# A change to a kernel

A Trainium2 kernel in raw Bass. Each change is traced through the code before it is run; then its result is given, and at the end why.

## The inputs

From the reference program:

~~~python
kernel_name = 'mk_conv_seq_d4_conv_nhwc384_r4_cfc780'
~~~

The reference program's inputs, by name, type and shape:

~~~text
x: float32 [16, 56, 56, 96]
L0_conv_mask_matrix: float32 [1024, 1, 49, 49]
L0_conv_norm1_scale: float32 [96]
L0_conv_norm1_bias: float32 [96]
L0_conv_qkv_w: float32 [96, 288]
L0_conv_qkv_b: float32 [288]
L0_conv_rel_bias_table: float32 [169, 12]
L0_conv_proj_w: float32 [96, 96]
L0_conv_proj_b: float32 [96]
L0_conv_norm2_scale: float32 [96]
L0_conv_norm2_bias: float32 [96]
L0_conv_mlp_w1: float32 [96, 384]
L0_conv_mlp_b1: float32 [384]
L0_conv_mlp_w2: float32 [384, 96]
L0_conv_mlp_b2: float32 [96]
L1_conv_norm1_w: float32 [96]
L1_conv_norm1_b: float32 [96]
L1_conv_qkv_w: float32 [96, 288]
L1_conv_qkv_b: float32 [288]
L1_conv_rel_bias_table: float32 [169, 12]
L1_conv_proj_w: float32 [96, 96]
L1_conv_proj_b: float32 [96]
L1_conv_norm2_w: float32 [96]
L1_conv_norm2_b: float32 [96]
L1_conv_mlp_w1: float32 [96, 384]
L1_conv_mlp_b1: float32 [384]
L1_conv_mlp_w2: float32 [384, 96]
L1_conv_mlp_b2: float32 [96]
L2_conv_norm1_w: float32 [96]
L2_conv_norm1_b: float32 [96]
L2_conv_qkv_w: float32 [288, 96]
L2_conv_qkv_b: float32 [288]
L2_conv_rel_bias_table: float32 [169, 12]
L2_conv_proj_w: float32 [96, 96]
L2_conv_proj_b: float32 [96]
L2_conv_norm2_w: float32 [96]
L2_conv_norm2_b: float32 [96]
L2_conv_fc1_w: float32 [384, 96]
L2_conv_fc1_b: float32 [384]
L2_conv_fc2_w: float32 [96, 384]
L2_conv_fc2_b: float32 [96]
L3_conv_ln1_g: float32 [96]
L3_conv_ln1_b: float32 [96]
L3_conv_qkv_w: float32 [96, 288]
L3_conv_qkv_b: float32 [288]
L3_conv_proj_w: float32 [96, 96]
L3_conv_proj_b: float32 [96]
L3_conv_rpb_table: float32 [169, 4]
L3_conv_ln2_g: float32 [96]
L3_conv_ln2_b: float32 [96]
L3_conv_fc1_w: float32 [96, 384]
L3_conv_fc1_b: float32 [384]
L3_conv_ln3_g: float32 [384]
L3_conv_ln3_b: float32 [384]
L3_conv_fc2_w: float32 [384, 96]
L3_conv_fc2_b: float32 [96]
~~~

## The kernel

This version passes the check below. Parts that the changes do not touch are left out, as marked.

~~~python
import numpy as np
import concourse.bass as bass
from concourse import mybir
from contextlib import ExitStack
F32 = mybir.dt.float32
ALU = mybir.AluOpType
ACT = mybir.ActivationFunctionType
AX = mybir.AxisListType
B, H, W, C = 16, 56, 56, 96
WS, SHIFT = 7, 3
N = WS * WS
NWR = H // WS
PAIRS_IMG = NWR * NWR // 2
ROW2 = 64
IMGS = 4
GROUPS = B // IMGS
NP = IMGS * PAIRS_IMG
QUAD = 4
NQ = NP // QUAD
HID = 4 * C
HC = HID // 128
LAYERS = 4
EPS = 1e-5
HEADS = [12, 12, 12, 4]
KEYROW = 4 * N
TABLE = 2 * WS - 1
P = 128
# ... lines 28 to 42 left out
class Unit:
    def __init__(self, index, count, offset=0):
        self.base, self.count, self.offset = index, count, offset
        self.static = isinstance(index, int)
    def __add__(self, d):
        return Unit(self.base, self.count, self.offset + d)
    def __sub__(self, d):
        return self + -d
    @property
    def index(self):
        return self.base + self.offset
    @property
    def done(self):
        return self.count + self.offset + 1
def constants():
# ... lines 58 to 62 left out
    half = (np.arange(2 * N) // N)[:, None]
# ... lines 64 to 83 left out
def build(nc, d, x_in, out):
    ctx = ExitStack()
    with ctx:
        def sb(name, shape):
            return ctx.enter_context(nc.sbuf_tensor(name, shape, F32))
        def sem(name):
            return ctx.enter_context(nc.semaphore(name))
        x = sb("x", [P, 2 * NP, C])
        mask0 = sb("mask0", [P, NP, N])
        mv = sb("mv", [P, NP, 2])
# ... lines 94 to 97 left out
        bst = sb("bst", [P, 2, QUAD, 6])
        agg = sb("agg", [P, 2, QUAD, 2])
# ... lines 100 to 112 left out
        gb = sb("gb", [C, LAYERS, 4])
        gb3 = sb("gb3", [P, 2, HC])
        bias = [sb(f"bias{l}", [P, 1 if l == 0 else 4, HEADS[l] * N]) for l in range(LAYERS)]
        hT = sb("hT", [C + 1, 2, 2, 2, N])
        QT = sb("QT", [P, 2, 3, 2, ROW2])
# ... lines 118 to 120 left out
        OT = sb("OT", [C + 1, 2, P])
# ... lines 122 to 124 left out
        h4 = sb("h4", [C + 1, 2, QUAD, P])
        G = sb("G", [P, 2, HC, QUAD * P])
# ... lines 127 to 132 left out
        def lend(of, rows, shape):
            flat, at = room[of]
            size = int(np.prod(shape))
            room[of][1] += size
            assert room[of][1] <= flat.shape[1]
            keys = "abcd"[:len(shape)]
            return flat[0:rows, at:at + size].rearrange(
                f"p ({' '.join(keys)}) -> p {' '.join(keys)}", **dict(zip(keys, shape)))
        S = lend("gl", P, [2, 12 * N])
        E = lend("gl", P, [2, 12 * N])
        Ot = lend("G", P, [2, C])
        xn = lend("G", P, [2, C])
        PT = lend("G", 2 * N, [2, 6, 2, N])
        Kbd = lend("G", P, [2, 2, 4, N])
        QT3 = lend("G", C, [2, 2, ROW2])
        room["G"][1] -= 2 * 2 * ROW2
        masked_bias = [lend("gl", P, [12, N]), lend("G", P, [12, N])]
        mask4 = G[:, 0, 0, 0:4 * N].rearrange("p (a b) -> p a b", a=4)
        ps = ctx.enter_context(nc.psum_tensor("ps", [P, 8, 512], F32))
        s_const = sem("const_loaded")
        s_braw = sem("bias_raw_loaded")
        s_braw0 = sem("first_bias_raw_loaded")
        s_bsec = sem("bias_raw_copied")
        s_tab = sem("bias_tables_ready")
        s_memset = sem("pads_set")
        s_x = sem("x_loaded")
        s_out = sem("x_stored")
        s_fin = sem("group_finished")
        a_xn, a_t1, a_ht, a_qkv, a_q, a_k, a_v, a_sc = (sem(n) for n in (
            "xn_ready", "xnT_done", "hT_ready", "qkv_done", "q_ready", "k_ready", "v_ready", "scores_done"))
        a_mb, a_bi, a_mx, a_sub, a_exp, a_pta, a_ptb, a_pte, a_pv = (sem(n) for n in (
            "bias_masked", "biased", "max_ready", "sub_ready", "exp_ready", "PT_first_done", "PT_second_done", "PT_ready", "pv_done"))
        a_rec, a_o, a_ot, a_ote, a_y, a_res = (sem(n) for n in (
            "recip_ready", "o_ready", "OT_done", "OT_ready", "y_done", "residual_done"))
        s_ones = sem("output_pads_set")
        s_stand = sem("waits_held")
        (x_bn, x_agg, x_mv), (a_bn, a_agg, a_mv), (m_bn, m_agg, m_mv) = (
            [sem(f"{when}_{what}") for what in ("bn_stats_done", "bn_aggr_done", "mean_var_kept")]
            for when in ("load", "attention", "mlp"))
        s_chain = sem("norm_chain")
        s_nm = sem("norm_mean_ready")
        s_avg = sem("average_done")
        s_pow = sem("image_rstd_ready")
        s_ve = sem("token_var_eps_ready")
        s_rstd = sem("token_rstd_ready")
        m_xn, m_c2, m_t, m_h, m_w1, m_g, m_w2, m_res = (sem(n) for n in (
            "mlp_xn_ready", "mlp_bias_added", "mlp_xnT_done", "mlp_hT_ready", "mlp_w1_done",
            "mlp_gelu_ready", "mlp_w2_done", "mlp_residual_done"))
        l_w1, l_g, l_bn, l_mv, l_vp, l_pow, l_n, l_t, l_e = (sem(n) for n in (
            "ln3_w1_done", "ln3_gelu_ready", "ln3_bn_done", "ln3_mean_var", "ln3_var_eps", "ln3_rstd",
            "ln3_normed", "ln3_T_done", "ln3_T_ready"))
        block = ctx.enter_context(nc.Block())
        Sps = ps[:, 0:3, 0:KEYROW]
        PTps = ps[0:2 * N, 3:5, 0:6 * N].rearrange("p b (j w q) -> p b j w q", j=3, w=2)
        Kps = ps[0:C, 5, 0:2 * N].rearrange("p (w n) -> p w n", w=2)
        Vps = ps[0:2 * N, 5, 2 * N:2 * N + 2 * C].rearrange("p (w n) -> p w n", w=2)
        T1ps = ps[0:C, 6, 0:P]
        OTps = ps[0:C, 6, P:2 * P]
        Qps = ps[0:C, 6, 2 * P:2 * P + 2 * N].rearrange("p (w n) -> p w n", w=2)
        Yps = ps[:, 7, 256:256 + C]
        LAYER_WAITS = LAYERS * NP
        RSTD_PHASES = 2 * LAYERS - 2
        def steps(eng, total, base, body, skew, unroll, full):
            for i in range(-skew, full):
                body(Unit(0, base, i), i, lambda d: 0 <= i + d < total)
            with eng.Fori(full, total - skew - unroll + 1, unroll) as r:
                n = eng.snap(base + r)
                nc.disable_value_cache = False
                for j in range(unroll):
                    body(Unit(r, n, j), j, lambda d: True)
                nc.disable_value_cache = True
            for i in range(total - skew, total + skew + 1):
                body(Unit(0, base, i), i, lambda d: 0 <= i + d < total)
        def pair_steps(eng, base, body):
            steps(eng, NP, base, body, 4, 4, 8)
        def quad_steps(eng, base, body):
            steps(eng, NQ, base, body, 2, 2, 4)
        def outputs_of(nh):
            width = 2 * (C // nh) + 2
            return ps[:, 7, 0:width * nh // 2].rearrange("p (b n) -> p b n", n=width)
        def min_unit(i, top):
            return i - (i.index - top) if i.static and i.index > top else i
        def stand(eng):
            eng.sem_inc(s_stand, 1)
        def waits(eng):
            def wait(s, p):
                if not (p.static and p.index < 0):
                    eng.wait_ge(s, p.done)
            return wait
        def runs():
            A = NWR
            for r in range(WS):
# ... lines 225 to 229 left out
                for a, row in rows:
                    for w in range(2):
                        for j in range(4):
# ... lines 233 to 236 left out
                            if w:
                                yield slice(q + cut, q + WS), a, j, row, (col + cut) % W
        def tokens(sp, g, store, s):
            dram = out if store else x_in
            rows_of = x[:, bass.ds((g % 2) * NP, NP), :].rearrange("p (a j) c -> p a j c", j=4)
            n = 0
            for q, a, j, row, col in runs():
                step = a.step or 1
                count = len(range(a.start, a.stop, step))
                far = bass.AP(dram.tensor, g * (IMGS * H * W * C) + (row * W + col) * C,
                              [[C, q.stop - q.start], [step * WS * W * C, count], [1, C]])
                near = rows_of[q, a, j, :]
                dst, src = (far, near) if store else (near, far)
                sp.dma_start(dst, src).then_inc(s, 16)
                n += 1
            return n
        def masks(sp, g):
            for m in range(IMGS):
                for w in range(2):
                    src = bass.AP(d["L0_conv_mask_matrix"].tensor,
                                  (g * IMGS + m) * (2 * PAIRS_IMG * N * N) + w * N * N,
                                  [[N, N], [2 * N * N, PAIRS_IMG], [1, N]])
                    sp.dma_start(mask0[ROW2 * w:ROW2 * w + N, m * PAIRS_IMG:(m + 1) * PAIRS_IMG, :],
                                 src).then_inc(s_x, 16)
        TOK_DMAS = len(list(runs()))
        LOADS = TOK_DMAS + 2 * IMGS
        n_const = [0]
        def stage(l):
            flat = gl[:, :, :, :].rearrange("p a b c -> p (a b c)")
            return flat[:, 12 * N * l:12 * N * l + HEADS[l] * N]
        def load_bias(eng, l, loaded):
            nh = HEADS[l]
            for r in range(WS):
                staged = stage(l)[WS * r:WS * (r + 1), :].rearrange("p (h a b) -> p h a b", h=nh, a=WS)
                for rk in range(WS):
                    src = bass.AP(d[names(l)["table"]].tensor, (r + rk) * TABLE,
                                  [[1, WS], [TABLE * TABLE, nh], [1, WS]])
                    eng.dma_start(staged[:, :, rk, :], src).then_inc(loaded, 16)
        @block.sync
        def _(sp):
            def load(dst, src):
                sp.dma_start(dst, src).then_inc(s_const, 16)
                n_const[0] += 16
            nc.disable_value_cache = True
            load(ident[:, :], d["ident"])
            load(kmask[:, :, :].rearrange("p a b -> p (a b)"), d["kmask"])
            load(vmask[:, :], d["vmask"])
            load(choose[:, :], d["choose"])
            load(vones[:, :], d["vones"])
            load(average[:, :], d["average"])
            for l in range(LAYERS):
                k = names(l)
                def row(name):
                    return d[k[name]].rearrange("(a n) -> a n", a=1)
                def col(name):
                    return d[k[name]].rearrange("(n a) -> n a", a=1)
                load(wqkv[0:C, l, :], d[k["wqkv"]])
                load(wqkv[C:C + 1, l, :], row("bqkv"))
                load(wp[0:C, l, :], d[k["wp"]])
                load(wp[C:C + 1, l, :], row("bp"))
                load(w1[0:C, l, :], d[k["w1"]])
                load(w1[C:C + 1, l, :], row("c1"))
                load(w2[:, l, :, :], d[k["w2"]].rearrange("(c p) n -> p c n", p=P))
                load(c2[:, l, :], row("c2").to_broadcast([P, C]))
                for j, n in enumerate(("g1", "b1", "g2", "b2")):
                    load(gb[:, l, j:j + 1], col(n))
            for j, n in enumerate(("L3_conv_ln3_g", "L3_conv_ln3_b")):
                for c in range(HC):
                    load(gb3[:, j, c:c + 1], d[n][P * c:P * (c + 1)].rearrange("(n a) -> n a", a=1))
            sp.wait_ge(s_memset, 2)
            tokens(sp, 0, False, s_x)
            masks(sp, 0)
            load(mask4[:, :, :].rearrange("p a b -> p (a b)"), d["mask4"])
            with sp.Fori(1, GROUPS) as g:
                sp.wait_ge(s_out, (g - 1) * (16 * TOK_DMAS))
                stand(sp)
                sp.wait_ge(s_x, g * (16 * LOADS))
                stand(sp)
                tokens(sp, g, False, s_x)
                sp.wait_ge(a_res, (g - 1) * LAYER_WAITS + NP)
                stand(sp)
                masks(sp, g)
                sp.wait_ge(s_fin, g)
                stand(sp)
                tokens(sp, g - 1, True, s_out)
            sp.wait_ge(s_fin, GROUPS)
            tokens(sp, GROUPS - 1, True, s_out)
            sp.wait_ge(s_out, GROUPS * (16 * TOK_DMAS))
            stand(sp)
        @block.gpsimd
        def _(pool):
            for t in (mask0, QT, G, gl):
                pool.memset(t[:], 0.0)
            for t in (hT, OT, h4):
                pool.memset(t[:], 1.0)
            for l in range(LAYERS):
                pool.memset(bias[l][:], 0.0)
            pool.memset(eps[:], EPS)
            pool.memset(neghalf[:], -0.5).then_inc(s_memset, 1)
# ... lines 336 to 342 left out
            with pool.Fori(0, GROUPS) as g:
                xb = pool.snap((g % 2) * NP, min_val=0, max_val=NP)
                for l in range(LAYERS):
                    base = pool.snap(g * LAYER_WAITS + l * NP)
                    mbase = pool.snap(g * (LAYERS * NQ) + l * NQ)
                    def norm(k):
                        if l == 0:
                            pool.wait_ge(s_nm, g * 2 + k + 1)
                            pool.tensor_tensor(rstd[:, 0:IMGS], vpe[:, 0:IMGS], neghalf[:, 0:IMGS],
                                               ALU.pow).then_inc(s_pow, 1)
                    def token_rstd(first, phase):
                        count = (g * RSTD_PHASES + phase) * NQ
                        count = count + first.index // QUAD if first.static else pool.snap(count + first.index // QUAD)
                        four = bass.ds(first.index, QUAD)
                        pool.tensor_tensor(rstd[:, four], mv[:, four, 1], eps[:, :], ALU.add).then_inc(s_ve, 1)
                        pool.wait_ge(s_ve, count + 1)
                        stand(pool)
                        pool.tensor_tensor(rstd[:, four], rstd[:, four], neghalf[:, :], ALU.pow).then_inc(s_rstd, 1)
# ... lines 361 to 379 left out
                    norm(1)
                    mwait = waits(pool)
                    def mlp(i, j0, on):
                        s = j0 % 2
                        if on(1):
                            p = i + 1
                            mwait(m_xn, p)
                            v = x[:, bass.ds(xb + p.index * QUAD, QUAD), :]
                            b = c2[:, l, :].unsqueeze(1).to_broadcast([P, QUAD, C])
                            pool.tensor_tensor(v, v, b, ALU.add).then_inc(m_c2, 1)
                        if l < LAYERS - 1 and on(-2):
                            mwait(m_mv, i - 2)
                            token_rstd(Unit((i - 2).index * QUAD, None), 2 * l)
                        if l == LAYERS - 1 and on(0):
                            pool.wait_ge(l_vp, g * NQ + i.index + 1)
                            pool.tensor_tensor(r3[:, s, :], vp3[:, s, :], neghalf[:, 0:QUAD],
                                               ALU.pow).then_inc(l_pow, 1)
                    quad_steps(pool, mbase, mlp)
        @block.scalar
        def _(act):
            act.wait_ge(s_memset, 2)
            load_bias(act, 0, s_braw0)
            act.wait_ge(s_const, n_const[0])
            with act.Fori(0, GROUPS) as g:
                for l in range(LAYERS):
                    base = act.snap(g * LAYER_WAITS + l * NP)
                    mbase = act.snap(g * (LAYERS * NQ) + l * NQ)
                    wait = waits(act)
                    nh = HEADS[l]
                    blocks = nh // 2
                    def attend(i, j, on):
                        t, o = j % 2, (j + 1) % 2
                        if on(-1):
                            wait(a_sub, i - 1)
                            act.activation(E[:, o, 0:nh * N], S[:, o, 0:nh * N], ACT.Exp).then_inc(a_exp, 1)
                        if on(1):
                            wait(a_qkv, i + 1)
# ... lines 417 to 433 left out
                        if on(-3):
                            if not on(2):
                                wait(a_ot, i - 3)
                            act.activation(OT[0:C, o, :], OTps, ACT.Copy).then_inc(a_ote, 1)
                        if on(2):
                            act.activation(
                                hT[0:C, t, :, :, :],
                                T1ps.rearrange("p (w q) -> p w q", w=2)[:, :, 0:N].unsqueeze(2)
                                .to_broadcast([C, 2, 2, N]),
                                ACT.Identity, bias=gb[:, l, 1:2], scale=gb[:, l, 0:1]).then_inc(a_ht, 1)
                        if on(-1) and blocks > 3:
                            wait(a_ptb, i - 1)
                            act.activation(PT[:, o, 3:6, :, :], PTps[:, 1, :, :, :], ACT.Copy).then_inc(a_pte, 1)
                    pair_steps(act, base, attend)
                    mwait = waits(act)
                    lbase = g * NQ
                    def mlp(i, j0, on):
                        s = j0 % 2
                        if on(1):
                            p, t = i + 1, (s + 1) % 2
                            mwait(m_t, p)
                            mwait(m_w1, p - 2)
                            act.activation(h4[0:C, t, :, :].rearrange("p a b -> p (a b)"),
                                           ps[0:C, t, :], ACT.Identity,
                                           bias=gb[:, l, 3:4], scale=gb[:, l, 2:3]).then_inc(m_h, 1)
                        if on(0):
                            mwait(m_w1, i)
                            mwait(m_w2, i - 2)
                            func = ACT.Gelu_apprx_tanh if l == 0 else ACT.Gelu
                            act.activation(
                                G[:, s, :, :].rearrange("p c (k q) -> p c k q", q=ROW2)[:, :, :, 0:N],
                                ps[:, 2:2 + HC, 0:2 * QUAD * N].rearrange("p c (k q) -> p c k q", q=N),
                                func).then_inc(m_g, 1)
                    def mlp3(i, j0, on):
                        s = j0 % 2
                        if on(1):
                            p, t = i + 1, (s + 1) % 2
                            mwait(m_t, p)
                            mwait(m_w1, p - 2)
                            act.activation(h4[0:C, t, :, :].rearrange("p a b -> p (a b)"),
                                           ps[0:C, 0, :], ACT.Identity,
                                           bias=gb[:, l, 3:4], scale=gb[:, l, 2:3]).then_inc(m_h, 1)
                            for j in range(QUAD):
                                act.wait_ge(l_w1, (lbase + p.index) * QUAD + j + 1)
                                if j == 0 and not (p.static and p.index < 2):
                                    act.wait_ge(l_t, lbase + p.index - 1)
                                act.activation(gl[:, t, j, :], ps[:, 1 + j % 2, 0:HID],
                                               ACT.Gelu).then_inc(l_g, 1)
                        if on(0):
                            act.wait_ge(l_t, lbase + i.index + 1)
                            mwait(m_w2, i - 2)
                            for c in range(HC):
                                last = act.activation(G[:, s, c, :], ps[:, 3 + c, :], ACT.Identity,
                                                      bias=gb3[:, 1, c:c + 1], scale=gb3[:, 0, c:c + 1])
                            last.then_inc(m_g, 1)
                    quad_steps(act, mbase, mlp3 if l == LAYERS - 1 else mlp)
        @block.tensor
        def _(pe):
            pe.wait_ge(s_const, n_const[0])
            with pe.Fori(0, GROUPS) as g:
                for l in range(LAYERS):
                    base = pe.snap(g * LAYER_WAITS + l * NP)
                    mbase = pe.snap(g * (LAYERS * NQ) + l * NQ)
                    wait = waits(pe)
                    nh = HEADS[l]
                    blocks = nh // 2
                    Ops = outputs_of(nh)
                    def norm0(k):
                        for n in range(2):
                            pe.wait_ge(s_avg, g * 8 + 4 * k + 2 * n + 1)
                            pe.matmul(ps[:, 7, 0:IMGS], average[:, :], isum[:, :],
                                      start=True, stop=True).then_inc(s_avg, 1)
                    if l == 0:
                        norm0(0)
                    def attend(i, j, on):
                        t, o = j % 2, (j + 1) % 2
                        def transposed(b):
                            return pe.matmul(
                                PTps[:, b // 3, b % 3, :, :].rearrange("p w q -> p (w q)"),
                                E[:, o, 2 * N * b:2 * N * (b + 1)], choose[:, :], start=True, stop=True)
                        def scores(k):
                            for w in range(2):
                                q = QT[:, t, k, w, :] if nh == 12 else QT3[0:C, t, w, :]
                                last = pe.matmul(Sps[ROW2 * w:ROW2 * (w + 1), k, :], q,
                                                 Kbd[0:P if nh == 12 else C, t, w, :, :].rearrange("p a b -> p (a b)"),
                                                 start=True, stop=True)
                            return last
# ... lines 521 to 545 left out
                        if on(-3):
                            wait(a_o, i - 3)
                            wait(a_q, min_unit(i + 1, NP - 1))
                            pe.transpose(OTps, Ot[:, o, :], ident[:, :]).then_inc(a_ot, 1)
                        if on(2):
# ... lines 551 to 572 left out
                    if l == 0:
                        norm0(1)
                    mwait = waits(pe)
                    lbase = g * NQ
                    def second(p, t):
                        mwait(m_g, p)
                        mwait(m_res, p - 2)
                        for j in range(QUAD):
                            for c in range(HC):
                                last = pe.matmul(ps[:, 6 + t, C * j:C * (j + 1)],
                                                 G[:, t, c, P * j:P * (j + 1)], w2[:, l, c, :],
                                                 start=(c == 0), stop=(c == HC - 1))
                        last.then_inc(m_w2, 1)
                    def first(p, t, bank):
                        mwait(m_xn, p)
                        for j in range(QUAD):
                            last = pe.transpose(ps[0:C, bank, P * j:P * (j + 1)], xn4[:, t, j, :], ident[:, :])
                        last.then_inc(m_t, 1)
                    def mlp(i, j0, on):
                        s = j0 % 2
                        o = (s + 1) % 2
                        if on(1):
                            mwait(m_h, i - 1)
                            first(i + 1, o, o)
                        if on(0):
                            mwait(m_h, i)
                            mwait(m_g, i - 1)
                            for c in range(HC):
                                last = pe.matmul(
                                    ps[:, 2 + c, 0:2 * QUAD * N].rearrange("p (k q) -> p k q", q=N),
                                    w1[:, l, P * c:P * (c + 1)],
                                    h4[:, s, :, :].rearrange("p a (w q) -> p (a w) q", q=ROW2)[:, :, 0:N],
                                    start=True, stop=True)
                            last.then_inc(m_w1, 1)
                        if on(-1):
                            second(i - 1, o)
                    def mlp3(i, j0, on):
                        s = j0 % 2
                        o = (s + 1) % 2
                        if on(1):
                            p = i + 1
                            mwait(m_h, p - 1)
                            first(p, o, 0)
                            mwait(m_h, p)
                            for j in range(QUAD):
                                k = (lbase + p.index) * QUAD + j
                                if not (p.static and p.index * QUAD + j < 2):
                                    pe.wait_ge(l_g, k - 1)
                                last = pe.matmul(ps[:, 1 + j % 2, 0:HID], h4[:, o, j, :], w1[:, l, :],
                                                 start=True, stop=True).then_inc(l_w1, 1)
                            pe.wait_ge(l_w1, (lbase + p.index + 1) * QUAD)
                            pe.sem_inc(m_w1, 1)
                        if on(0):
                            pe.wait_ge(l_n, lbase + i.index + 1)
                            mwait(m_g, i - 1)
                            for j in range(QUAD):
                                for c in range(HC):
                                    last = pe.transpose(ps[:, 3 + c, P * j:P * (j + 1)],
                                                        gl[:, s, j, P * c:P * (c + 1)], ident[:, :])
                            last.then_inc(l_t, 1)
                        if on(-1):
                            second(i - 1, o)
                    quad_steps(pe, mbase, mlp3 if l == LAYERS - 1 else mlp)
        @block.vector
        def _(dve):
            dve.memset(x[:], 0.0).then_inc(s_memset, 1)
            dve.wait_ge(s_memset, 2)
            dve.wait_ge(s_const, n_const[0])
            for t in range(4):
                dve.tensor_copy(Vbd[:, t, :, :, 16:18].rearrange("p a b n -> p (a b) n"),
                                vones[:, :].unsqueeze(1).to_broadcast([2 * N, 12, 2]))
            dve.wait_ge(s_braw, 16 * (LAYERS - 1) * WS * WS)
            dve.wait_ge(s_braw0, 16 * WS * WS)
            dve.wait_ge(s_bsec, 16 * LAYERS)
            for l in range(LAYERS):
                nh = HEADS[l]
                for v in range(1 if l == 0 else 4):
                    for w in range(2):
                        r = slice(ROW2 * w, ROW2 * w + N)
                        dst = bias[l][r, v, :].rearrange("p (h k) -> p h k", k=N)
                        src = stage(l)[r, :].rearrange("p (h k) -> p h k", k=N)[:, :, ::-1]
                        if l == 0:
                            last = dve.tensor_copy(dst, src)
                        else:
                            last = dve.tensor_tensor(dst, src, mask4[r, v, :].unsqueeze(1).to_broadcast([N, nh, N]),
                                                     ALU.add)
                last.then_inc(s_tab, 1)
            dve.wait_ge(s_tab, LAYERS)
            with dve.Fori(0, GROUPS) as g:
                xb = dve.snap((g % 2) * NP, min_val=0, max_val=NP)
                dve.wait_ge(s_x, (g + 1) * (16 * LOADS))
                stand(dve)
                def stats(u, at, n, t, bn):
                    stand(dve)
                    for j in range(n):
                        last = dve.bn_stats(bst[:, t, j, :], x[:, xb + (at + j), :])
                    last.then_inc(bn, 1)
                def aggregate(u, n, t, bn, ag):
                    dve.wait_ge(bn, u.done)
                    stand(dve)
                    for j in range(n):
                        last = dve.bn_aggr(agg[:, t, j, :], bst[:, t, j, :])
                    last.then_inc(ag, 1)
                def keep(u, at, n, t, ag, kept):
                    dve.wait_ge(ag, u.done)
                    dve.tensor_copy(mv[:, bass.ds(at, n), :], agg[:, t, 0:n, :]).then_inc(kept, 1)
                def all_stats(u, at, n, t, bn, ag, kept):
                    stats(u, at, n, t, bn)
                    aggregate(u, n, t, bn, ag)
                    keep(u, at, n, t, ag, kept)
                def load_stats(i, j, on):
                    if on(0):
                        stats(i, i.index * QUAD, QUAD, j % 2, x_bn)
                    if on(-1):
                        aggregate(i - 1, QUAD, (j + 1) % 2, x_bn, x_agg)
                        keep(i - 1, (i - 1).index * QUAD, QUAD, (j + 1) % 2, x_agg, x_mv)
                steps(dve, NQ, g * NQ, load_stats, 2, 2, 2)
                for l in range(LAYERS):
                    base = dve.snap(g * LAYER_WAITS + l * NP)
                    mbase = dve.snap(g * (LAYERS * NQ) + l * NQ)
                    wait = waits(dve)
                    nh = HEADS[l]
                    kind = 0 if nh == 12 else 1
                    blocks = nh // 2
                    n = nh * N
                    dh = C // nh
                    def norm(k):
                        if l > 0:
                            dve.wait_ge(s_rstd, (g * RSTD_PHASES + 2 * l - 1 + k) * NQ)
                            stand(dve)
                            return
                        if k:
                            dve.wait_ge(a_mv, base + NP)
                        else:
                            dve.wait_ge(x_mv, (g + 1) * NQ)
                        done = g * 2 + k
                        chain = g * 8 + 4 * k
                        means = mv[:, :, 0].rearrange("p (i a) -> p i a", i=IMGS)
                        dev = vpe[:, :].rearrange("p (i a) -> p i a", i=IMGS)
                        imb = imean[:, :].unsqueeze(2).to_broadcast([P, IMGS, PAIRS_IMG])
                        ch = g * 12 + 6 * k
                        dve.reduce_sum(isum[:, :], means, axis=AX.X).then_inc(s_avg, 1)
                        dve.wait_ge(s_avg, chain + 2)
                        dve.tensor_copy(imean[:, :], ps[:, 7, 0:IMGS]).then_inc(s_chain, 1)
                        dve.wait_ge(s_chain, ch + 1)
                        dve.tensor_tensor(dev, means, imb, ALU.subtract).then_inc(s_chain, 1)
                        dve.wait_ge(s_chain, ch + 2)
                        dve.tensor_tensor(vpe[:, :], vpe[:, :], vpe[:, :], ALU.mult).then_inc(s_chain, 1)
                        dve.wait_ge(s_chain, ch + 3)
                        dve.tensor_tensor(vpe[:, :], vpe[:, :], mv[:, :, 1], ALU.add).then_inc(s_chain, 1)
                        dve.wait_ge(s_chain, ch + 4)
                        dve.reduce_sum(isum[:, :], dev, axis=AX.X).then_inc(s_avg, 1)
                        dve.wait_ge(s_avg, chain + 4)
                        dve.tensor_scalar(vpe[:, 0:IMGS], ps[:, 7, 0:IMGS], EPS, None, ALU.add).then_inc(s_nm, 1)
                        dve.tensor_copy(means, imb).then_inc(s_chain, 1)
                        dve.wait_ge(s_pow, done + 1)
                        dve.tensor_copy(dev, rstd[:, 0:IMGS].unsqueeze(2).to_broadcast([P, IMGS, PAIRS_IMG])
                                        ).then_inc(s_chain, 1)
# ... lines 731 to 733 left out
                    def normed(dst, p):
                        return dve.tensor_scalar(dst, x[:, xb + p, :], mv[:, p, 0:1], scale[:, bass.ds(p, 1)],
                                                 ALU.subtract, ALU.mult)
                    norm(0)
                    Ops = outputs_of(nh)
                    if nh == 4:
                        dve.tensor_copy(Vbd3[:, :, :, :, 48:50].rearrange("p s t w n -> p (s t w) n"),
                                        vones[:, :].unsqueeze(1).to_broadcast([2 * N, 16, 2]))
                    dve.memset(ps[:, 7, 0:256], 1.0).then_inc(s_ones, 1)
                    dve.wait_ge(s_ones, g * LAYERS + l + 1)
                    low = [None]
                    def attend(i, j, on):
# ... lines 746 to 749 left out
                        if on(-4):
                            wait(a_y, r)
                            dve.tensor_tensor(x[:, xb + r.index, :], Yps, x[:, xb + r.index, :], ALU.add).then_inc(a_res, 1)
                        if l > 0 and on(0) and j % 4 == 0:
                            low[0] = 2 * (((i.index // 4) % NWR + 1) // NWR)
                            if not i.static:
                                low[0] = dve.snap(low[0], min_val=0, max_val=2)
                        if on(0):
                            if l == 0:
                                b = masked_bias[t].rearrange("p h k -> p (h k)")
                                dve.wait_ge(a_mb, g * NP + i.index + 1)
                                if not i.static:
                                    stand(dve)
                            else:
                                b = bias[l][:, bass.ds(low[0], 2), :][:, (j % 4) // 3, :]
                            dst, scores = S[:, t, 0:n], Sps[:, 0, :]
                            if nh == 12:
                                b, dst, scores = (b.rearrange("p (g n) -> p g n", g=3),
                                                  dst.rearrange("p (g n) -> p g n", g=3), Sps)
                            wait(a_sc, i)
                            dve.tensor_tensor(dst, scores, b, ALU.add).then_inc(a_bi, 1)
                        if on(-4):
                            wait(a_res, r)
                            stats(r, r.index, 1, t, a_bn)
                        if on(-3):
                            wait(a_pv, i - 3)
                            dve.reciprocal(rec[:, 0:nh].rearrange("p (t a) -> p t a", a=2),
                                           Ops[:, :, 2 * dh:2 * dh + 2]).then_inc(a_rec, 1)
                        if on(-4):
                            aggregate(r, 1, t, a_bn, a_agg)
                        if on(-3):
                            wait(a_rec, i - 3)
                            dve.tensor_tensor(
                                Ot[:, o, :].rearrange("p (t a n) -> p t a n", t=blocks, a=2),
                                Ops[:, :, 0:2 * dh].rearrange("p t (a n) -> p t a n", a=2),
                                rec[:, 0:nh].rearrange("p (t a) -> p t a", a=2).unsqueeze(3)
# ... lines 786 to 790 left out
                        if on(1):
                            wait(a_qkv, i + 1)
                            dve.tensor_tensor(
                                Kbd[0:C, o, :, :, :], Kps.unsqueeze(2).to_broadcast([C, 2, 4, N]),
                                kmask[:, kind, :].unsqueeze(1).unsqueeze(3).to_broadcast([C, 2, 4, N]),
                                ALU.mult).then_inc(a_k, 1)
                            vb, vm = (Vbd, vmask[:, 0:16]) if nh == 12 else (Vbd3, vmask[:, 16:64])
                            dve.tensor_tensor(
                                vb[:, u, :, :, 0:2 * dh].rearrange("p t w n -> p w t n"),
                                Vps.rearrange("p w (t n) -> p w t n", t=blocks),
                                vm.unsqueeze(1).unsqueeze(1).to_broadcast([2 * N, 2, blocks, 2 * dh]),
                                ALU.mult).then_inc(a_v, 1)
                        if on(-4):
                            keep(r, r.index, 1, t, a_agg, a_mv)
                    pair_steps(dve, base, attend)
                    norm(1)
                    mwait = waits(dve)
                    lbase = dve.snap(g * NQ)
                    last_layer = l == LAYERS - 1
                    def mlp(i, j0, on):
                        s = j0 % 2
                        o = (s + 1) % 2
                        if last_layer and on(0):
                            dve.wait_ge(l_pow, lbase + i.index + 1)
                            for j in range(QUAD):
                                last = dve.tensor_scalar(gl[:, s, j, :], gl[:, s, j, :], mv3[:, s, j, 0:1],
                                                         r3[:, s, j:j + 1], ALU.subtract, ALU.mult)
                            last.then_inc(l_n, 1)
                        if on(2):
                            p = i + 2
                            mwait(m_t, p - 2)
                            for j in range(QUAD):
                                last = normed(xn4[:, s, j, :], p.index * QUAD + j)
                            last.then_inc(m_xn, 1)
                        if last_layer and on(1):
                            p = i + 1
                            for j in range(QUAD):
                                dve.wait_ge(l_g, (lbase + p.index) * QUAD + j + 1)
                                last = dve.bn_stats(bst[:, o, j, :], gl[:, o, j, :])
                            last.then_inc(l_bn, 1)
                            dve.wait_ge(l_bn, lbase + p.index + 1)
                            stand(dve)
                            for j in range(QUAD):
                                last = dve.bn_aggr(mv3[:, o, j, :], bst[:, o, j, :])
                            last.then_inc(l_mv, 1)
                            dve.wait_ge(l_mv, lbase + p.index + 1)
                            dve.tensor_scalar(vp3[:, o, :], mv3[:, o, :, 1], EPS, None, ALU.add).then_inc(l_vp, 1)
                        if on(-1):
                            p = i - 1
                            mwait(m_w2, p)
                            mwait(m_c2, p)
                            v = x[:, bass.ds(xb + p.index * QUAD, QUAD), :]
                            dve.tensor_tensor(v, ps[:, 6 + o, 0:QUAD * C].rearrange("p (a c) -> p a c", c=C), v,
                                              ALU.add).then_inc(m_res, 1)
                            if not last_layer:
                                mwait(m_res, p)
                                all_stats(p, p.index * QUAD, QUAD, o, m_bn, m_agg, m_mv)
                    quad_steps(dve, mbase, mlp)
                dve.wait_ge(m_res, (g + 1) * (LAYERS * NQ))
                for s in (m_bn, m_agg, m_mv):
                    dve.sem_inc(s, NQ)
                dve.sem_inc(s_fin, 1)
_CONST = constants()
def kernel(**inputs):
    import concourse.bacc as _bacc
    from concourse.bass_utils import run_bass_kernel_spmd as _run
    nc = _bacc.Bacc("TRN2", target_bir_lowering=False, num_devices=1)
    arrays, d = {}, {}
    def give(name, a):
        a = np.ascontiguousarray(a)
        arrays[name + "_dram"] = a
        d[name] = nc.dram_tensor(name + "_dram", a.shape, mybir.dt.from_np(a.dtype), kind="ExternalInput").ap()
# ... lines 863 to 872 left out
    out = nc.dram_tensor("out_0_dram", (B, H, W, C), F32, kind="ExternalOutput").ap()
# ... lines 874 to 877 left out
~~~

## The check

Each version is built for the chip and then run in the instruction-level simulator with its race detector on. The run must end, and the outputs must be finite and agree with the reference within bounds. A version can fail by a data race, a semaphore race, a deadlock, NaN or inf, wrong values, a read of memory that it has not written, or a refusal by the build. The simulator fills memory that was never written with NaN and refuses most reads of bytes that still belong to an earlier tile. The race detector takes semaphore waits and drains, with what follows from them, as order. Queue order serves between TensorE's matmuls and transposes, except in the row-tile case below; on another engine it does not order a compute instruction's write after an earlier compute instruction's read, whatever the distance. It also counts as data races, when nothing orders them, two engines on one PSUM bank and 32-partition quadrant, reads included; two matmuls from different row tiles of one tiling mode into one bank and quadrant; and two Pool instructions in which different Q7 cores both read or both write the same 16 partitions, the cores being counted from each operand's start partition. A wait on an engine's compute instruction covers its earlier compute instructions. Most reads of SBUF or PSUM bytes last written under another tensor's name are refused, padding included.

## Change 1, to the kernel above

~~~diff
--- before.py
+++ after.py
@@ -156,6 +156,7 @@
         s_tab = sem("bias_tables_ready")
         s_memset = sem("pads_set")
         s_x = sem("x_loaded")
+        s_next = sem("next_group_loaded")
         s_out = sem("x_stored")
         s_fin = sem("group_finished")
         a_xn, a_t1, a_ht, a_qkv, a_q, a_k, a_v, a_sc = (sem(n) for n in (
@@ -307,18 +308,21 @@
             tokens(sp, 0, False, s_x)
             masks(sp, 0)
             load(mask4[:, :, :].rearrange("p a b -> p (a b)"), d["mask4"])
+            sp.wait_ge(s_x, 16 * LOADS)
+            stand(sp)
             with sp.Fori(1, GROUPS) as g:
-                sp.wait_ge(s_out, (g - 1) * (16 * TOK_DMAS))
-                stand(sp)
-                sp.wait_ge(s_x, g * (16 * LOADS))
-                stand(sp)
                 tokens(sp, g, False, s_x)
                 sp.wait_ge(a_res, (g - 1) * LAYER_WAITS + NP)
                 stand(sp)
                 masks(sp, g)
+                sp.wait_ge(s_x, (g + 1) * (16 * LOADS))
+                sp.sem_inc(s_next, 1)
                 sp.wait_ge(s_fin, g)
                 stand(sp)
                 tokens(sp, g - 1, True, s_out)
+                sp.wait_ge(s_out, g * (16 * TOK_DMAS))
+                stand(sp)
+            sp.sem_inc(s_next, 1)
             sp.wait_ge(s_fin, GROUPS)
             tokens(sp, GROUPS - 1, True, s_out)
             sp.wait_ge(s_out, GROUPS * (16 * TOK_DMAS))
@@ -468,11 +472,6 @@
                         s = j0 % 2
                         if on(1):
                             p, t = i + 1, (s + 1) % 2
-                            mwait(m_t, p)
-                            mwait(m_w1, p - 2)
-                            act.activation(h4[0:C, t, :, :].rearrange("p a b -> p (a b)"),
-                                           ps[0:C, 0, :], ACT.Identity,
-                                           bias=gb[:, l, 3:4], scale=gb[:, l, 2:3]).then_inc(m_h, 1)
                             for j in range(QUAD):
                                 act.wait_ge(l_w1, (lbase + p.index) * QUAD + j + 1)
                                 if j == 0 and not (p.static and p.index < 2):
@@ -486,6 +485,13 @@
                                 last = act.activation(G[:, s, c, :], ps[:, 3 + c, :], ACT.Identity,
                                                       bias=gb3[:, 1, c:c + 1], scale=gb3[:, 0, c:c + 1])
                             last.then_inc(m_g, 1)
+                        if on(2):
+                            p = i + 2
+                            mwait(m_t, p)
+                            mwait(m_w1, p - 2)
+                            act.activation(h4[0:C, s, :, :].rearrange("p a b -> p (a b)"),
+                                           ps[0:C, 0, :], ACT.Identity,
+                                           bias=gb[:, l, 3:4], scale=gb[:, l, 2:3]).then_inc(m_h, 1)
                     quad_steps(act, mbase, mlp3 if l == LAYERS - 1 else mlp)
         @block.tensor
         def _(pe):
@@ -611,8 +617,6 @@
                         o = (s + 1) % 2
                         if on(1):
                             p = i + 1
-                            mwait(m_h, p - 1)
-                            first(p, o, 0)
                             mwait(m_h, p)
                             for j in range(QUAD):
                                 k = (lbase + p.index) * QUAD + j
@@ -630,6 +634,9 @@
                                     last = pe.transpose(ps[:, 3 + c, P * j:P * (j + 1)],
                                                         gl[:, s, j, P * c:P * (c + 1)], ident[:, :])
                             last.then_inc(l_t, 1)
+                        if on(2):
+                            mwait(m_h, i + 1)
+                            first(i + 2, s, 0)
                         if on(-1):
                             second(i - 1, o)
                     quad_steps(pe, mbase, mlp3 if l == LAYERS - 1 else mlp)
@@ -658,35 +665,35 @@
                                                      ALU.add)
                 last.then_inc(s_tab, 1)
             dve.wait_ge(s_tab, LAYERS)
+            def stats(u, half, at, n, t, bn):
+                stand(dve)
+                for j in range(n):
+                    last = dve.bn_stats(bst[:, t, j, :], x[:, half + (at + j), :])
+                last.then_inc(bn, 1)
+            def aggregate(u, n, t, bn, ag):
+                dve.wait_ge(bn, u.done)
+                stand(dve)
+                for j in range(n):
+                    last = dve.bn_aggr(agg[:, t, j, :], bst[:, t, j, :])
+                last.then_inc(ag, 1)
+            def keep(u, at, n, t, ag, kept):
+                dve.wait_ge(ag, u.done)
+                dve.tensor_copy(mv[:, bass.ds(at, n), :], agg[:, t, 0:n, :]).then_inc(kept, 1)
+            def all_stats(u, half, at, n, t, bn, ag, kept):
+                stats(u, half, at, n, t, bn)
+                aggregate(u, n, t, bn, ag)
+                keep(u, at, n, t, ag, kept)
+            dve.wait_ge(s_x, 16 * LOADS)
+            def load_stats(i, j, on):
+                if on(0):
+                    stats(i, 0, i.index * QUAD, QUAD, j % 2, x_bn)
+                if on(-1):
+                    aggregate(i - 1, QUAD, (j + 1) % 2, x_bn, x_agg)
+                    keep(i - 1, (i - 1).index * QUAD, QUAD, (j + 1) % 2, x_agg, x_mv)
+            steps(dve, NQ, 0, load_stats, 2, 2, 2)
             with dve.Fori(0, GROUPS) as g:
                 xb = dve.snap((g % 2) * NP, min_val=0, max_val=NP)
-                dve.wait_ge(s_x, (g + 1) * (16 * LOADS))
-                stand(dve)
-                def stats(u, at, n, t, bn):
-                    stand(dve)
-                    for j in range(n):
-                        last = dve.bn_stats(bst[:, t, j, :], x[:, xb + (at + j), :])
-                    last.then_inc(bn, 1)
-                def aggregate(u, n, t, bn, ag):
-                    dve.wait_ge(bn, u.done)
-                    stand(dve)
-                    for j in range(n):
-                        last = dve.bn_aggr(agg[:, t, j, :], bst[:, t, j, :])
-                    last.then_inc(ag, 1)
-                def keep(u, at, n, t, ag, kept):
-                    dve.wait_ge(ag, u.done)
-                    dve.tensor_copy(mv[:, bass.ds(at, n), :], agg[:, t, 0:n, :]).then_inc(kept, 1)
-                def all_stats(u, at, n, t, bn, ag, kept):
-                    stats(u, at, n, t, bn)
-                    aggregate(u, n, t, bn, ag)
-                    keep(u, at, n, t, ag, kept)
-                def load_stats(i, j, on):
-                    if on(0):
-                        stats(i, i.index * QUAD, QUAD, j % 2, x_bn)
-                    if on(-1):
-                        aggregate(i - 1, QUAD, (j + 1) % 2, x_bn, x_agg)
-                        keep(i - 1, (i - 1).index * QUAD, QUAD, (j + 1) % 2, x_agg, x_mv)
-                steps(dve, NQ, g * NQ, load_stats, 2, 2, 2)
+                next_xb = dve.snap(((g + 1) % 2) * NP, min_val=0, max_val=NP)
                 for l in range(LAYERS):
                     base = dve.snap(g * LAYER_WAITS + l * NP)
                     mbase = dve.snap(g * (LAYERS * NQ) + l * NQ)
@@ -770,7 +777,7 @@
                             dve.tensor_tensor(dst, scores, b, ALU.add).then_inc(a_bi, 1)
                         if on(-4):
                             wait(a_res, r)
-                            stats(r, r.index, 1, t, a_bn)
+                            stats(r, xb, r.index, 1, t, a_bn)
                         if on(-3):
                             wait(a_pv, i - 3)
                             dve.reciprocal(rec[:, 0:nh].rearrange("p (t a) -> p t a", a=2),
@@ -807,6 +814,10 @@
                     mwait = waits(dve)
                     lbase = dve.snap(g * NQ)
                     last_layer = l == LAYERS - 1
+                    if last_layer:
+                        dve.wait_ge(s_next, g + 1)
+                        stand(dve)
+                    next_count = dve.snap((g + 1) * NQ)
                     def mlp(i, j0, on):
                         s = j0 % 2
                         o = (s + 1) % 2
@@ -835,6 +846,10 @@
                             last.then_inc(l_mv, 1)
                             dve.wait_ge(l_mv, lbase + p.index + 1)
                             dve.tensor_scalar(vp3[:, o, :], mv3[:, o, :, 1], EPS, None, ALU.add).then_inc(l_vp, 1)
+                        if last_layer and on(0):
+                            u = Unit(0, next_count, i.index) if i.static else Unit(
+                                i.base, dve.snap(next_count + i.base), i.offset)
+                            all_stats(u, next_xb, i.index * QUAD, QUAD, s, x_bn, x_agg, x_mv)
                         if on(-1):
                             p = i - 1
                             mwait(m_w2, p)
@@ -844,7 +859,7 @@
                                               ALU.add).then_inc(m_res, 1)
                             if not last_layer:
                                 mwait(m_res, p)
-                                all_stats(p, p.index * QUAD, QUAD, o, m_bn, m_agg, m_mv)
+                                all_stats(p, xb, p.index * QUAD, QUAD, o, m_bn, m_agg, m_mv)
                     quad_steps(dve, mbase, mlp)
                 dve.wait_ge(m_res, (g + 1) * (LAYERS * NQ))
                 for s in (m_bn, m_agg, m_mv):
~~~

### Trace

**Step 1. Hunks in order.**
- New semaphore `s_next`.
- SP: the `s_x` and `s_out` waits move from loop top to the preamble and loop bottom; `s_next` is incremented once per trip and once after the loop.
- ACT `mlp3`: the `h4` activation (bank 0 to `h4`) moves from `on(1)` for p = i+1 to the end of the body under `on(2)` for p = i+2, slot `s`.
- PE `mlp3`: `first(..., 0)` (writes bank 0) moves the same way.
- DVE: `stats` and `all_stats` gain `half`; `load_stats` runs once before the group loop on half 0; the per-group `s_x` wait goes; `next_xb` is added.
- DVE last layer: wait on `s_next`, then `all_stats` of the next group in `on(0)`, using `bst`, `agg`, `mv`, `x_bn`, `x_agg`, `x_mv`.
- Sizes: NP = 128, NQ = 32, GROUPS = 4.

**Step 2. SP counts.** Does each load still follow the store of the same half?
- Trip g = 1: `tokens(sp, 1, ...)` fills half 1, which no store reads yet. The trip ends with `s_fin` 1, store 0, and `s_out` at 16·TOK_DMAS.
- Trip 2 then fills half 0, whose store is complete.
- Trip 3 fills half 1 after `s_out` at 2·16·TOK_DMAS.

`s_x` reaches 16·LOADS before trip 1 and (g+1)·16·LOADS inside trip g, so each group's increments are complete before the next group's begin. No partial sum from two groups can satisfy a wait. Only the full 16 of each DMA means landed data, as the Trainium skill's DMA page states. The final store follows `s_fin` 4 and `s_out` at three groups.

**Step 3. `s_next`: can it starve DVE?** Group 0's last layer needs 1. SP gives that in trip 1, after `a_res` at NP (group 0, layer 0) and the loads; neither needs group 0 to finish. Group 1 needs 2: trip 2 starts after `s_fin` 1 and store 0, and needs only group 1's layer 0. Group 3 needs 4: the increment after the loop follows `s_fin` 3 and store 2, both independent of group 3. There is no cycle.

At g = 3, `next_xb` is (4 % 2)·128 = 0, so the statistics read group 2's finished rows. Those are written and finite, and nothing loads there again. SP's last store concerns half 1.

**Step 4. Is the next group's x ordered before the read?** `dve.wait_ge(s_next, g + 1)` follows SP's `sem_inc`, which follows its `s_x` wait. The chain covers every token and mask DMA. For group 0, `dve.wait_ge(s_x, 16 * LOADS)` covers the first pass, and the memset of `x` precedes the loads through `s_memset`.

The removed per-group wait may also have served other engines. Pool's mask work is in left-out lines, but from group 1 on `norm(0)` still follows `x_mv`, which follows `s_next`. Anything that came through `s_nm` or later DVE increments remains covered.

**Step 5. Counts for `x_*`.** The initial pass gives 32 with base 0. In group 0, static quad 0 has `Unit(0, next_count, 0)`, so done is 32+0+1 = 33. In the loop with r = 4, j = 1, the unit has base 4, count 32+4, offset 1, so done is 38, which is quad 5's increment. The last quad gives 64, and group 1's `norm(0)` waits for `x_mv` at (1+1)·32 = 64. `all_stats` runs for i = 0..31 once each: static 0..3, dynamic 4..29, static 30 and 31. The counts agree. The `m_*` make-up increments of NQ are untouched, because the new work uses the `x_*` semaphores.

**Step 6. Overwriting `mv` under last-layer readers.** Body i writes `mv` quad i, while `normed` reads quad i in body i-2. Queue order does not order a DVE write after that read, so a wait is needed. In body i, `on(2)` executes `mwait(m_t, p - 2)` = `m_t(i)`; PE gives it after `m_xn(i)`, the increment on the last `normed` of quad i.

For i = 30 and 31, `on(2)` is false. There `dve.wait_ge(l_pow, ...)` applies: Pool gives it after `l_vp(i)`, a DVE instruction issued in body i-1, after `normed(i)`. A wait on it covers earlier DVE instructions.

Pool's reads of `mv[:, four, 1]` for the last attention phase are complete because `norm(1)` at l = 3 waits `s_rstd` for (6g + 6)·NQ. In last-layer `mlp`, `token_rstd` is excluded by `l < LAYERS - 1`. The hazard closes.

**Step 7. `bst` and `agg` sharing.** In body i, the gl statistics use `bst[:, o]` and the new ones use `bst[:, s]`. Body i-1's gl statistics used that same physical slot; their `bn_aggr` was waited through `l_mv`. The reverse reuse, body i+1's gl statistics in `s` of body i, comes after `keep` waits `x_agg`, so the aggregate's read is over. `agg[:, s]` is rewritten in body i+2; body i+1's `x_bn` wait covers body i's `keep`. Attention's uses of both buffers are behind `norm(1)`, and the next group's are behind `norm(0)`'s `x_mv` wait.

**Step 8. `mlp3` as a three-engine pipeline: is there a deadlock?**
- Body -2: DVE norms quad 0; PE runs `first(0)` with `m_h(-1)` skipped; ACT writes `h4[0]`, giving `m_h(0)`.
- Body -1: PE runs W1 of quad 0, pacing on `l_g`; ACT's GELUs supply it. DVE norms quad 1 before waiting `l_g`. PE waits `m_h(0)` and transposes quad 1; ACT writes `h4[1]`.
- Body 0: PE runs W1 of quad 1 with `m_h(1)` given; ACT GELUs it. DVE gives `l_n(0)` first, then norms quad 2. PE gives `l_t(0)`, then `first(2)`; ACT gives `m_g(0)`, then `h4[0]` for quad 2 after `m_w1(0)`.
- Body 1: `m_h(2)` is available. DVE's `on(-1)` waits `m_w2(0)`, from `second(0)`, whose inputs are ready.

Middle bodies repeat this. In bodies 30 and 31, `on(2)` is off on all three engines together. DVE's new waits in the bodies concern only its own semaphores. No cycle appears.

**Step 9. Bank 0 and `h4`.** Could `first(i+2)` write bank 0 while ACT still reads quad i+1? `mwait(m_h, i + 1)` closes that. At body -2 the earlier bank 0 reader is DVE's score addition; `m_xn(0)` comes from a later DVE instruction. ACT's write to `h4[s]` waits `m_w1(i)`, which PE gives after waiting all four `l_w1` of quad i. Slot parity holds: (i+2) % 2 = s, and PE reads `h4[:, o]` one body later.

Banks 1 and 2 keep the `l_g` waits, banks 3 to 5 keep `m_g`, and 6 and 7 keep `m_res`. The GELU in body -1 no longer sits behind `m_t` in that body, but `l_w1` follows `m_h`, which follows `m_t`. Writing `gl` over the lent `S` and `E` therefore still comes after attention.

**Step 10. Operands.** The new DVE statistics use the earlier shapes and fp32 SBUF operands. `next_xb` is bounded to 0..NP, so the x slice stays below 2·NP. A few more DVE registers are used; the printed lines give no limit that this crosses.

**Step 11. Weighing.** Left-out parts of `attend`, `norm` and `runs` are not altered. The riskiest new access is `keep` writing next-group `mv` during the current MLP. `mwait(m_t, p - 2)` closes it, with `l_pow` for the last two quads. No fault was found, so the forecast is a pass, with a small remainder for register use and unseen lines.

Verdict before the run: it passes the check (chance of passing: 88 in 100).

### Result

The version passed the check.

## Why change 1 passed

A near version failed with a semaphore race:

~~~text
SemaphoreRace: DVE (I-22169) waits for semaphore $106 x_loaded >= 3776, which can be met by SP (I-113) (incremented it to 16), SP (I-114) (incremented it to 32), SP (I-115) (incremented it to 48), SP (I-116) (incremented it to 64), SP (I-117) (incremented it to 80), SP (I-118) (incremented it to 96), SP (I-119) (incremented it to 112), SP (I-120) (incremented it to 128), SP (I-121) (incremented it to 144), SP (I-122) (incremented it to 160), SP (I-123) (incremented it to 176), SP (I-124) (incremented it to 192), SP (I-125) (incremented it to 208), SP (I-126) (incremented it to 224), SP (I-127) (incremented it to 240), SP (I-128) (incremented it to 256), SP (I-129) (incremented it to 272), SP [cut]
~~~

From that version to this one:

~~~diff
--- before.py
+++ after.py
@@ -309,4 +309,6 @@
             masks(sp, 0)
             load(mask4[:, :, :].rearrange("p a b -> p (a b)"), d["mask4"])
+            sp.wait_ge(s_x, 16 * LOADS)
+            stand(sp)
             with sp.Fori(1, GROUPS) as g:
                 tokens(sp, g, False, s_x)
~~~

The near version broke at the shared counter `s_x`. DVE's first statistics pass begins with `dve.wait_ge(s_x, 16 * LOADS)`; the message gives the threshold as 3776, so LOADS is 236. That wait is only sound if the 3776 can come only from group 0's DMAs.

In the near version SP issued group 0's tokens and masks and then entered the loop, where `tokens(sp, g, False, s_x)` at once adds group 1's increments to the same semaphore. Early completions from group 1 could then stand in for late ones from group 0, and `bn_stats` could read rows not yet landed. The message calls DVE's wait on `x_loaded` a semaphore race and lists the SP increments by which it "can be met"; the list is cut before any increment that can be told to be group 1's, so their part is read from the code and from the repair.

The two added lines, `sp.wait_ge(s_x, 16 * LOADS)` and `stand(sp)`, are the only difference. They hold group 1's DMAs back until all of group 0's have counted. Inside the loop `sp.wait_ge(s_x, (g + 1) * (16 * LOADS))` does the same for later groups. In the kernel before the change, `sp.wait_ge(s_x, g * (16 * LOADS))` at the loop top gave this protection.

The deciding rule comes from the message and from the Trainium skill's DMA page: DMAs in flight on one semaphore can fill each other's count.

On a chip. No chip run of this version is shown, and a pass in the simulator leaves that open.

The trace in hindsight. The forecast was right. Step 2 decided it: it saw that each group's increments finish before the next group's begin, so "No partial sum from two groups can satisfy a wait". The pass shows that the checker found no fault in the `mv` overwrite of step 6, the slot sharing of step 7 or the reordered pipeline of steps 8 and 9, and that the register use left open in step 10 did not stop the build. Step 4 rested partly on left-out lines for Pool's mask work.

To carry over. When the waits around a DMA loop are moved, check for every wait on a shared load semaphore that the next batch's DMAs cannot be issued before the earlier batch has reached its full count, the first trip included.
